# A change to a kernel

A Trainium2 kernel in raw Bass. Each change is traced through the code before it is run; then its result is given, and at the end why.

## The inputs

The reference program's inputs, by name, type and shape:

~~~text
L0_attn_inputs: float32 [8, 512, 128]
L0_attn_wq0: float32 [128, 128]
L0_attn_wq1: float32 [128, 128]
L0_attn_wk0: float32 [128, 128]
L0_attn_wk1: float32 [128, 128]
L0_attn_wv: float32 [128, 128]
L0_attn_wo: float32 [128, 128]
L0_attn_l0: float32 [8]
L0_attn_l1: float32 [8]
L0_attn_l2: float32 [8]
L0_attn_l3: float32 [8]
L0_attn_ln_w: float32 [16, 8]
L0_attn_ln_b: float32 [16, 8]
L0_ffn_gate_w: float32 [128, 4]
L0_ffn_gate_b: float32 [4]
L0_ffn_sw1: float32 [2, 128, 512]
L0_ffn_sb1: float32 [2, 512]
L0_ffn_sw2: float32 [2, 512, 128]
L0_ffn_sb2: float32 [2, 128]
L0_ffn_rw1: float32 [4, 128, 512]
L0_ffn_rb1: float32 [4, 512]
L0_ffn_rw2: float32 [4, 512, 128]
L0_ffn_rb2: float32 [4, 128]
L1_attn_Wq: float32 [128, 128]
L1_attn_bq: float32 [128]
L1_attn_Wk: float32 [128, 128]
L1_attn_bk: float32 [128]
L1_attn_Wv: float32 [128, 128]
L1_attn_bv: float32 [128]
L1_attn_Wo: float32 [128, 128]
L1_attn_bo: float32 [128]
L1_ffn_router_w: float32 [64, 128]
L1_ffn_correction_bias: float32 [64]
L1_ffn_up_w: float32 [64, 128, 64]
L1_ffn_down_w: float32 [64, 64, 128]
L1_ffn_shared_up_w: float32 [128, 256]
L1_ffn_shared_down_w: float32 [256, 128]
L2_attn_ln_w: float32 [128]
L2_attn_ln_b: float32 [128]
L2_attn_Wq: float32 [128, 128]
L2_attn_Wk: float32 [128, 128]
L2_attn_Wv: float32 [128, 256]
L2_attn_conv_q: float32 [128, 4]
L2_attn_conv_k: float32 [128, 4]
L2_attn_conv_v: float32 [256, 4]
L2_attn_Wb: float32 [128, 4]
L2_attn_Wa: float32 [128, 4]
L2_attn_A_log: float32 [4]
L2_attn_dt_bias: float32 [4]
L2_attn_Wg: float32 [128, 256]
L2_attn_norm_w: float32 [64]
L2_attn_Wo: float32 [256, 128]
L2_ffn_gate_w: float32 [128, 8]
L2_ffn_gate_b: float32 [8]
L2_ffn_w1: float32 [8, 128, 512]
L2_ffn_b1: float32 [8, 512]
L2_ffn_w2: float32 [8, 512, 128]
L2_ffn_b2: float32 [8, 128]
L3_attn_Wq: float32 [128, 1024]
L3_attn_Wk: float32 [128, 1024]
L3_attn_Wv: float32 [128, 1024]
L3_attn_Wo: float32 [1024, 128]
L3_attn_bo: float32 [128]
L3_attn_rel_pos_bias: float32 [16, 128]
L3_ffn_w_gate: int32 [384, 128]
L3_ffn_w_up: int32 [384, 128]
L3_ffn_w_down: int32 [128, 384]
~~~

## The kernel

This version passes the check below. Parts that the changes do not touch are left out, as marked.

~~~python
from contextlib import ExitStack, contextmanager
import numpy as np
import concourse.bass as bass
from concourse import mybir
P = 128
D = 128
B, T = 8, 512
NT = B * T // P
QT = T // P
EPS = 1e-5
ALU = mybir.AluOpType
ACT = mybir.ActivationFunctionType
# ... lines 13 to 19 left out
    def sb(self, name, shape, dt=F32):
        return self.ctx.enter_context(self.nc.sbuf_tensor(f"{self.name}_{name}", shape, dt))
    def ps(self, name, shape, dt=F32):
        return self.ctx.enter_context(self.nc.psum_tensor(f"{self.name}_{name}", shape, dt))
    def sem(self, name):
        s = self.ctx.enter_context(self.nc.semaphore(f"{self.name}_{name}"))
        self.sems.append(s)
        return s
@contextmanager
def phase(nc, name):
    with ExitStack() as ctx:
        p = Phase(nc, ctx, name, None)
        yield p
        nums = sorted(s.num for s in p.sems)
        if nums:
            with nc.Block() as block:
                @block.gpsimd
                def _(pool):
                    starts = [n for n in nums if n - 1 not in nums]
                    for a in starts:
                        pool.sem_clear(range(a, next(n for n in range(a, a + len(nums) + 1) if n not in nums)))
# ... lines 41 to 46 left out
        self.eng, self.sem, self.per, self.k = eng, sem, per, 0
# ... lines 48 to 59 left out
def norm_phase(nc, R, name, combine, ahead, second=None, store=None):
# ... lines 61 to 79 left out
            def _(sp):
                ahead(sp)
            @block.gpsimd
            def _(pool):
                nc.gpsimd.memset(half[:, :], -0.5).then_inc(s_half, 1)
                pool.wait_ge(s_half, 1)
                for n in range(B + 1):
                    if n < B:
                        pool.wait_ge(s_var, n + 1)
                        nc.gpsimd.tensor_tensor(rs[:, n], ve[:, n], half[:, :], ALU.pow).then_inc(s_rs, 1)
                    if second and n:
                        pool.wait_ge(s_var2, n)
                        nc.gpsimd.tensor_tensor(rs2[:, n - 1], ve2[:, n - 1], half[:, :], ALU.pow).then_inc(s_rs2, 1)
# ... lines 93 to 207 left out
NH, DH = 16, 8
# ... lines 209 to 238 left out
def project_phase(nc, R, name, M2, early, parts, vtok, arr, qscale=False, mean=None):
    w, bias, extra, s_w = early
    with phase(nc, name) as p:
# ... lines 242 to 245 left out
        ps = p.ps("ps", [P, 2, T])
# ... lines 247 to 267 left out
        NBODY = B // 2
        with nc.Block() as block:
# ... lines 270 to 318 left out
            def _(act):
                act.wait_ge(s_w, 16 * nw)
                def body(i, first, last):
                    at = At(act, i)
                    for u in range(2):
# ... lines 324 to 343 left out
                        nc.scalar.activation(vtok[:, bass.ds((i * 2 + u) * NH, NH), :, :DH],
                                             pvt[:, u].rearrange("p (q h d) -> p h q d", q=QT, h=NH), ACT.Copy).then_inc(s_v, 1)
                        if mean is not None:
                            act.wait_ge(s_mean, at(2, u + 1))
                            nc.scalar.activation(mean["sum"][:, bass.ds((i * 2 + u) * QT, QT), :], pm[:, u, :QT * NH].rearrange("p (q h) -> p q h", h=NH), ACT.Copy).then_inc(s_mcp, 1)
                run_bodies(act, NBODY, body)
            @block.vector
            def _(dve):
                dve.wait_ge(s_w, 16 * nw)
                def body(i, first, last):
                    at = At(dve, i)
                    for u in range(2):
                        for m in range(M2):
                            g = u * M2 + m
                            x, r1 = full[:, g % 2], rest[:, g % 2]
                            pt = part[:, g % 4]
# ... lines 360 to 372 left out
                            nc.vector.tensor_tensor(pt[:, 2], r1, pt[:, 1], ALU.subtract).then_inc(s_split, 1)
                run_bodies(dve, NBODY, body)
def attend_phase(nc, R, name, maps, arr, vtok, heads, lamb=None, negmax=None, aside=None):
    N = B * NH
    UN = 4
    GH = UN // maps
# ... lines 379 to 394 left out
    PER = NP2 // QT
    with phase(nc, name) as p:
# ... lines 397 to 421 left out
        s_st = p.sem("st")
# ... lines 423 to 434 left out
        with nc.Block() as block:
# ... lines 436 to 489 left out
            def _(pe):
# ... lines 491 to 510 left out
                def turn_maxima(at, h, early):
# ... lines 512 to 514 left out
                    if not (early and h < 3):
                        pe.wait_ge(s_st, of(at, 1, h, -2))
                    nc.tensor.transpose(pMT[:IT, :P], mx[:, h % NB], R.ident[:, :]).then_inc(s_mt, 1)
# ... lines 518 to 545 left out
                def turn_results(at, g, early, ahead):
                    pe.wait_ge(s_oT, of(at, 1, g, 1))
                    pe.wait_ge(s_m0, of(at, 1, g, 1 + ahead))
                    if not early:
                        pe.wait_ge(s_st, of(at, 1, g, 0))
# ... lines 551 to 583 left out
            def _(act):
# ... lines 585 to 594 left out
                def results(at, g, early):
# ... lines 596 to 598 left out
                    nc.scalar.activation(oT[:, g % 2], pO[:, :], ACT.Copy).then_inc(s_oT, 1)
# ... lines 600 to 610 left out
            def _(dve):
# ... lines 612 to 631 left out
                def store(at, i, g, k):
# ... lines 633 to 635 left out
                    shape = [P, GH, QT, DH]
# ... lines 637 to 640 left out
                    elif k == 1 and maps == 1:
                        V.tensor_tensor(dst, res[:, :, :, :DH], inv.broadcast_to(shape), ALU.mult).then_inc(s_st, 1)
# ... lines 643 to 647 left out
                    elif maps == 2:
                        V.tensor_tensor(dst, dst, o1[:, :, :, :], ALU.add).then_inc(s_st, 1)
# ... lines 650 to 672 left out
def outproj_phase(nc, R, name, heads, early, mask=None):
    w, extra, s_w, loads = early
    with phase(nc, name) as p:
# ... lines 676 to 686 left out
        s_eps, s_c, s_sq, s_var, s_rs, s_h, s_t, s_hT, s_y, s_out = (
# ... lines 688 to 691 left out
        with nc.Block() as block:
            @block.vector
            def _(dve):
# ... lines 695 to 705 left out
                def scale(n):
                    dve.wait_ge(s_rs, n + 1)
                    V.reciprocal(rs[:, n % 2], rs[:, n % 2])
                    if n >= 4:
                        dve.wait_ge(s_t, n - 3)
# ... lines 711 to 713 left out
                def chosen(n):
                    if n >= 4:
                        dve.wait_ge(s_t, n - 3)
                    m = mask[:, :, n * NH:(n + 1) * NH].rearrange("p q (h o) -> p q h o", o=1).broadcast_to([P, QT, NH, DH])
                    V.tensor_tensor(four(hb[:, n % 4]), src(n), m, ALU.mult).then_inc(s_h, 1)
                def result(n):
                    dve.wait_ge(s_y, n + 1)
                    V.tensor_tensor(R.s[:, n * QT:(n + 1) * QT, :], pY[:, n % 2], extra, ALU.add).then_inc(s_out, 1)
# ... lines 722 to 739 left out
            def _(act):
# ... lines 741 to 750 left out
                def leave(n):
                    act.wait_ge(s_t, n + 1)
# ... lines 753 to 756 left out
                    else:
                        nc.scalar.activation(hT[:, n % 2], pT[:, n % 2], ACT.Copy).then_inc(s_hT, 1)
                def result(n):
                    act.wait_ge(s_y, n + 1)
                    nc.scalar.activation(R.s[:, n * QT:(n + 1) * QT, :], pY[:, n % 2], ACT.Copy).then_inc(s_out, 1)
# ... lines 762 to 781 left out
            def _(pe):
                pe.wait_ge(s_w, loads)
                def turn(n):
# ... lines 785 to 787 left out
                    for q in range(QT):
                        ins = nc.tensor.transpose(pT[:, n % 2, q * P:(q + 1) * P], hb[:, n % 4, q], R.ident[:, :])
                    ins.then_inc(s_t, 1)
                def project(n):
                    pe.wait_ge(s_hT, n + 1)
                    if n >= 2:
                        pe.wait_ge(s_out, n - 1)
# ... lines 795 to 797 left out
                turn(0)
                for n in range(B):
                    if n + 1 < B:
                        turn(n + 1)
                    project(n)
def layer0_attention(nc, R, t, early, out):
    with ExitStack() as ctx:
        keep = lambda name, shape: ctx.enter_context(nc.sbuf_tensor(name, shape, F32))
# ... lines 806 to 808 left out
        with phase(nc, "arr0") as p:
# ... lines 810 to 813 left out
def logits_phase(nc, R, name, early, NE, lg, xT=None, func=ACT.Copy):
    xT = R.xnT if xT is None else xT
    w, b, s_w = early
    with phase(nc, name) as p:
        lT = p.sb("lT", [NE, 2, T])
        pl = p.ps("pl", [P, 2, T])
        pt = p.ps("pt", [P, 2, T])
        s_l, s_lT, s_t, s_lg = p.sem("l"), p.sem("lT"), p.sem("t"), p.sem("lg")
        NBODY = B // 2
        with nc.Block() as block:
            @block.tensor
            def _(pe):
                pe.wait_ge(s_w, 32)
                def body(i, first, last):
# ... lines 828 to 832 left out
                    for u in range(2):
# ... lines 834 to 837 left out
                        for q in range(QT):
                            ins = nc.tensor.transpose(pt[:, u, q * NE:(q + 1) * NE], lT[:, u, q * P:(q + 1) * P], R.ident[:NE, :NE])
                        ins.then_inc(s_t, 1)
                run_bodies(pe, NBODY, body)
            @block.scalar
            def _(act):
                act.wait_ge(s_w, 32)
                def body(i, first, last):
                    at = At(act, i)
                    for u in range(2):
                        act.wait_ge(s_l, at(2, u + 1))
                        if not first:
                            act.wait_ge(s_t, at(2, u - 1))
                        nc.scalar.activation(lT[:, u], pl[:NE, u], ACT.Identity, bias=b[:, :]).then_inc(s_lT, 1)
                    for u in range(2):
                        act.wait_ge(s_t, at(2, u + 1))
                        nc.scalar.activation(lg[:, bass.ds((i * 2 + u) * QT, QT), :],
                                             pt[:, u, :QT * NE].rearrange("p (q e) -> p q e", e=NE), func).then_inc(s_lg, 1)
                run_bodies(act, NBODY, body)
def top2_phase(nc, R, name, lg, NE, lower, wts, normalise, capacity=None, constants=None):
    with phase(nc, name) as p:
# ... lines 859 to 866 left out
        if capacity:
# ... lines 868 to 871 left out
            one = p.sb("one", [P, NT])
# ... lines 873 to 875 left out
        with nc.Block() as block:
            @block.sync
            def _(sp):
                sp.dma_start(lo[:, :], lower).then_inc(s_c, 16)
                if capacity:
                    sp.dma_start(tri[:, 0], constants["upto"]).then_inc(s_c, 16)
                    sp.dma_start(tri[:, 1], constants["ones"]).then_inc(s_c, 16)
            @block.scalar
            def _(act):
                act.wait_ge(s_sub, 1)
                nc.scalar.activation(pr[:, :, :], pr[:, :, :], ACT.Exp).then_inc(s_exp, 1)
            if capacity:
                @block.tensor
                def _(pe):
                    pe.wait_ge(s_c, 48)
                    pe.wait_ge(s_sel, 1)
                    flat = rank[:, :, :].rearrange("p t e -> p (t e)")
                    nc.tensor.matmul(pc[:, 0, :NT * NE], tri[:, 0], flat, start=True, stop=True)
                    nc.tensor.matmul(pc[:, 1, :NT * NE], tri[:, 1], flat, start=True, stop=True).then_inc(s_cnt, 1)
            @block.vector
            def _(dve):
# ... lines 897 to 920 left out
                if capacity:
# ... lines 922 to 924 left out
                    then(nc.vector.memset(one[:, :], 1.0))
                    for e in range(NE):
                        nc.vector.tensor_tensor_scan(run[:, e], one[:, :], tot[:, :, e], 0.0, ALU.mult, ALU.add)
# ... lines 928 to 932 left out
def turn_weights_phase(nc, R, name, wts, NE, wT, b2=None):
    with phase(nc, name) as p:
        st = p.sb("st", [P, 2, QT, NE])
        wt = p.sb("wt", [NE, 2, T])
        b = p.sb("b", [NE, D]) if b2 is not None else None
        pt = p.ps("pt", [P, 2, T])
        pf = p.ps("pf", [P, 2, T])
        s_b, s_st, s_t, s_wt, s_f, s_out = p.sem("b"), p.sem("st"), p.sem("t"), p.sem("wt"), p.sem("f"), p.sem("out")
        NBODY = B // 2
        with nc.Block() as block:
            if b2 is not None:
                @block.sync
                def _(sp):
                    sp.dma_start(b[:, :], b2).then_inc(s_b, 16)
            @block.vector
            def _(dve):
                if b2 is None:
                    nc.vector.memset(R.f[:, :, :], 0.0)
                def body(i, first, last):
                    at = At(dve, i)
                    for u in range(2):
                        n = i * 2 + u
                        if not first:
                            dve.wait_ge(s_t, at(2, u - 1))
                        dve.nop(nofuse=True)
                        nc.vector.tensor_copy(st[:, u], wts[:, bass.ds(n * QT, QT), :]).then_inc(s_st, 1)
                    for u in range(2):
                        n = i * 2 + u
                        if b2 is not None:
                            dve.wait_ge(s_f, at(2, u + 1))
                            dve.nop(nofuse=True)
                            nc.vector.tensor_copy(R.f[:, bass.ds(n * QT, QT), :].rearrange("p q d -> p (q d)"), pf[:, u]).then_inc(s_out, 1)
                run_bodies(dve, NBODY, body)
            @block.scalar
            def _(act):
                def body(i, first, last):
                    at = At(act, i)
                    for u in range(2):
                        act.wait_ge(s_t, at(2, u + 1))
                        if b2 is not None:
                            if not first:
                                act.wait_ge(s_f, at(2, u - 1))
                            nc.scalar.activation(wt[:, u], pt[:NE, u], ACT.Copy).then_inc(s_wt, 1)
                        else:
                            nc.scalar.activation(wT[:NE, bass.ds((i * 2 + u) * T, T)], pt[:NE, u], ACT.Copy).then_inc(s_wt, 1)
                run_bodies(act, NBODY, body)
            @block.tensor
            def _(pe):
                if b2 is not None:
                    pe.wait_ge(s_b, 16)
                def body(i, first, last):
                    at = At(pe, i)
                    for u in range(2):
                        pe.wait_ge(s_st, at(2, u + 1))
                        if not first:
                            pe.wait_ge(s_wt, at(2, u - 1))
                        for q in range(QT):
                            ins = nc.tensor.transpose(pt[:NE, u, q * P:(q + 1) * P], st[:, u, q], R.ident[:, :])
                        ins.then_inc(s_t, 1)
                    for u in range(2):
                        if b2 is not None:
                            pe.wait_ge(s_wt, at(2, u + 1))
                            if not first:
                                pe.wait_ge(s_out, at(2, u - 1))
                            for q in range(QT):
                                ins = nc.tensor.matmul(pf[:, u, q * P:(q + 1) * P], wt[:, u, q * P:(q + 1) * P], b[:, :], start=True, stop=True)
                            ins.then_inc(s_f, 1)
                run_bodies(pe, NBODY, body)
def experts_phase(nc, R, name, NE, w1, b1, w2, wts, U=4):
    with phase(nc, name) as p:
# ... lines 1003 to 1017 left out
        NBODY = NE // 2
        IT = 2 * B
        with nc.Block() as block:
            @block.sync
            def _(sp):
                sp.dma_start(bb[:, :, :], b1).then_inc(s_b, 16)
                def body(i, first, last):
                    at = At(sp, i)
                    for v in range(2):
                        e = i * 2 + v
                        if not first:
                            sp.wait_ge(s_o, at(IT, B * (v - 1)))
                        sp.dma_start(a1[:, v].rearrange("p u f -> p (u f)"), w1[bass.ds(e, 1), :, :].rearrange("o p f -> (o p) f")).then_inc(s_w[v], 16)
                        sp.dma_start(a2[:, v].rearrange("p u f -> p (u f)"), w2[bass.ds(e, 1), :, :].rearrange("o p f -> (o p) f")).then_inc(s_w[v], 16)
                run_bodies(sp, NBODY, body)
            @block.gpsimd
            def _(pool):
                pool.wait_ge(s_b, 16)
                def body(i, first, last):
                    at = At(pool, i)
                    for v in range(2):
                        if not first:
                            pool.wait_ge(s_h, at(IT * U, B * U * (v - 1)))
                        nc.gpsimd.tensor_copy(bs[:, v], bb[:, bass.ds(i * 2 + v, 1), :].rearrange("p o u -> p (o u)")).then_inc(s_bs, 1)
                run_bodies(pool, NBODY, body)
            @block.tensor
            def _(pe):
# ... lines 1045 to 1070 left out
                run_bodies(pe, NBODY, body)
            @block.scalar
            def _(act):
                def body(i, first, last):
                    at = At(act, i)
                    for g in range(IT):
                        v = g // B
                        if g % B == 0:
                            act.wait_ge(s_bs, at(2, v + 1))
                        for u in range(U):
                            k = g * U + u
                            act.wait_ge(s_up, at(IT * U, k + 1))
                            nc.scalar.activation(h[:, u % 2], ph[:, u % 2], ACT.Relu, bias=bs[:, v, u:u + 1]).then_inc(s_h, 1)
                run_bodies(act, NBODY, body)
            @block.vector
            def _(dve):
# ... lines 1087 to 1099 left out
                run_bodies(dve, NBODY, body)
def layer0_gate(nc, R, t, early):
    with ExitStack() as ctx:
        lg = ctx.enter_context(nc.sbuf_tensor("lg0", [P, NT, 4], F32))
        wts = ctx.enter_context(nc.sbuf_tensor("wts0", [P, NT, 6], F32))
        logits_phase(nc, R, "lg_0", early, 4, lg)
        top2_phase(nc, R, "top0", lg, 4, t["lower4"], wts, False)
        with phase(nc, "half0") as p:
            with nc.Block() as block:
                @block.vector
                def _(dve):
# ... lines 1111 to 1117 stand in the diff
        sp_ = p.sb("sp", [P, QT, N])
        sT = p.sb("sT", [P, T])
        m8 = p.sb("m8", [P, 8])
        mk = p.sb("mk", [P, T])
# ... lines 1122 to 1129 stand in the diff
                    ins = nc.vector.scalar_tensor_tensor(
                        out=sp_[:, q].rearrange("p (b h) -> p b h", h=NH),
                        in0=total[:, :, :].rearrange("p (b q) h -> p b q h", q=QT)[:, :, q],
                        scalar=-scale / T, in1=negmax[:, :].rearrange("p (b h q) -> p b h q", h=NH, q=QT)[:, :, :, q],
                        op0=ALU.mult, op1=ALU.subtract)
                ins.then_inc(s_sp, 1)
                dve.wait_ge(s_t, 1)
                nc.vector.tensor_copy(sT[:, :], pT[:, :])
                dve.drain()
                full, more = divmod(count, 8)
# ... lines 1140 to 1144 left out
                        dve.drain()
                    nc.vector.match_replace(sT[:, :], m8[:, :], sT[:, :], GONE)
                    dve.drain()
                nc.vector.tensor_scalar(mk[:, :], sT[:, :], GONE, None, ALU.is_equal).then_inc(s_mk, 1)
                dve.wait_ge(s_m, 1)
                nc.vector.tensor_copy(mask[:, :, :].rearrange("p q n -> p (q n)"), pM[:, :])
            @block.tensor
            def _(pe):
                pe.wait_ge(s_sp, 1)
# ... lines 1154 to 1159 stand in the diff
                ins.then_inc(s_m, 1)
def layer1_attention(nc, R, t, early, out, sc, consts, s_in, comb, cT):
    with ExitStack() as ctx:
        keep = lambda name, shape: ctx.enter_context(nc.sbuf_tensor(name, shape, F32))
        heads = keep("heads1", [P, B * NH * QT, DH])
        vtok = keep("v1", [P, B * NH, QT, DH + 1])
        negmax = keep("negmax", [P, B * NH * QT])
        total = keep("total", [P, B * QT, NH])
        mask = keep("mask1", [P, QT, B * NH])
        parts = nc.dram_tensor("parts1", (2, B * NH, 1, 3, DH, T), BF16).ap()
        with phase(nc, "arr1") as p:
            arr = Arrivals(p, 1, parts, R.ext1, t["gain1"])
# ... lines 1172 to 1179 stand in the diff
    NE, G = 64, 8
    CH = 4
    cb, lo = consts
    with phase(nc, name) as p:
        sf = p.sb("sf", [P, CH, NE])
        hi1 = p.sb("hi1", [P, CH * G, 4])
        lo1 = p.sb("lo1", [P, CH * G, 4])
        hi2 = p.sb("hi2", [P, CH * G, 2])
        lo2 = p.sb("lo2", [P, CH * G, 2])
# ... lines 1189 to 1204 left out
        def step(dve, i, k):
# ... lines 1206 to 1252 left out
                V.tensor_tensor(ms[:, :, :], sf[:, :, :], sc[:, bass.ds(i * CH, CH), :], ALU.mult)
            elif k == 19:
                V.reduce_sum(sm[:, :, 0], ms[:, :, :], AX.X)
            elif k == 20:
                V.tensor_scalar(sm[:, :, :], sm[:, :, :], 1e-20, None, ALU.add)
            elif k == 21:
                V.reciprocal(sm[:, :, :], sm[:, :, :])
            elif k == 22:
                V.tensor_tensor(ms[:, :, :], ms[:, :, :], sm[:, :, :].broadcast_to([P, CH, NE]), ALU.mult)
# ... lines 1262 to 1301 stand in the diff
    SLOTS = 2 * B // PER
    HALF_P = P // 2
    with phase(nc, name) as p:
        a = p.sb("a", [P, 2, 2, P])
        c = p.sb("c", [P, SLOTS, PER * T])
        r = p.sb("r", [P, RING, T])
        m = p.sb("m", [P, RING, T])
        h = p.sb("h", [P, RING, T])
        ph = p.ps("ph", [P, RING, T])
        po = p.ps("po", [P, RING, T])
# ... lines 1312 to 1319 left out
        NBODY = NPAIR // 2
        IT = 2 * B
        with nc.Block() as block:
            @block.sync
            def _(sp):
                def body(i, first, last):
# ... lines 1326 to 1333 left out
                    for n in range(SLOTS):
# ... lines 1335 to 1337 left out
                        for k in range(2):
                            src = cT[bass.ds((i * 2 + v) * 2 + k, 1), part * PER * T:(part + 1) * PER * T]
# ... lines 1340 to 1343 left out
                run_bodies(sp, NBODY, body)
            @block.gpsimd
            def _(pool):
                def body(i, first, last):
                    at = At(pool, i)
                    for g in range(IT):
                        pool.wait_ge(s_r, at(IT, g + 1))
                        pool.wait_ge(s_m, at(IT, g + 1))
                        if not (first and g < RING):
                            pool.wait_ge(s_o, at(IT, g + 1 - RING))
                        nc.gpsimd.tensor_tensor(h[:, g % RING], m[:, g % RING], r[:, g % RING], ALU.mult).then_inc(s_h, 1)
                run_bodies(pool, NBODY, body)
            @block.tensor
            def _(pe):
# ... lines 1358 to 1382 left out
                run_bodies(pe, NBODY, body)
            @block.scalar
            def _(act):
                def body(i, first, last):
                    at = At(act, i)
                    for g in range(IT):
                        act.wait_ge(s_up, at(IT, g + 1))
                        if not (first and g < RING):
                            act.wait_ge(s_h, at(IT, g + 1 - RING))
                        nc.scalar.activation(r[:, g % RING], ph[:, g % RING], ACT.Relu).then_inc(s_r, 1)
                run_bodies(act, NBODY, body)
            @block.vector
            def _(dve):
# ... lines 1396 to 1420 left out
                run_bodies(dve, NBODY, body)
def layer3_gate(nc, R, t):
    U = 3
    with phase(nc, "glu") as p:
# ... lines 1425 to 1432 left out
        NBODY = B // 2
        IT = 2 * U
        with nc.Block() as block:
            @block.sync
            def _(sp):
                sp.dma_start(wi[:, :, :, :].rearrange("p k u f -> p (k u f)"), t["w3"]).then_inc(s_in, 16)
            @block.scalar
            def _(act):
                def body(i, first, last):
                    at = At(act, i)
                    for k in range(IT):
                        act.wait_ge(s_up, at(IT, k + 1))
                        if not (first and k < 2):
                            act.wait_ge(s_h, at(IT, k - 1))
                        nc.scalar.activation(g[:, k % 2], pg[:, k % 2], ACT.Silu).then_inc(s_g, 1)
                run_bodies(act, NBODY, body)
            @block.tensor
            def _(pe):
# ... lines 1451 to 1475 left out
                run_bodies(pe, NBODY, body)
            @block.vector
            def _(dve):
# ... lines 1479 to 1499 left out
                run_bodies(dve, NBODY, body)
def layer3_attention(nc, R, t):
    PAIRS, DW = 8, 64
    IR = 2 * QT
    ROWS = PAIRS * IR
# ... lines 1505 to 1510 left out
    with phase(nc, "att3") as p:
# ... lines 1512 to 1518 left out
        S = p.sb("S", [P, RING, T])
# ... lines 1520 to 1541 left out
        s_t = p.sem("t")
# ... lines 1543 to 1555 left out
        with nc.Block() as block:
            @block.sync
            def _(sp):
# ... lines 1559 to 1561 left out
                def body(i, first, last):
                    at = At(sp, i)
                    for m in range(PAIRS):
# ... lines 1565 to 1570 left out
                        if not begin:
                            sp.wait_ge(s_mx, at(ROWS, IR * (m - 1)))
# ... lines 1573 to 1594 left out
            def _(pe):
# ... lines 1596 to 1609 left out
                def scores(at, t_, first):
# ... lines 1611 to 1613 left out
                    if not (first and t_ < 2):
                        pe.wait_ge(s_mx, at(ROWS, 2 * t_ - 2))
# ... lines 1616 to 1620 left out
                def turn(at, r, first):
                    j = split(r)[2]
                    pe.wait_ge(s_n, at(ROWS, r + 1))
                    if not (first and r < 2):
                        wait_copy(pe, at, r - 2)
                    for k in range(j + 1):
                        ins = nc.tensor.transpose(pT[:, r % 2, k * P:(k + 1) * P], E[:, r % IR, k * P:(k + 1) * P], R.ident[:, :])
                    ins.then_inc(s_t, 1)
# ... lines 1629 to 1651 left out
                def body(i, first, last):
                    at = At(pe, i)
                    if first:
# ... lines 1655 to 1661 left out
                        turn(at, 0, True)
                        turn(at, 1, True)
                    for s in range(STEPS):
# ... lines 1665 to 1676 left out
                        if not (last and s + 1 >= STEPS):
                            turn(at, 2 * s + 2, first)
                            turn(at, 2 * s + 3, first)
# ... lines 1680 to 1686 left out
            def _(act):
                def leave(at, k, m, first):
# ... lines 1689 to 1696 left out
                    nc.scalar.activation(dst, pA[:, :], ACT.Copy).then_inc(s_pc, 1)
                def expo(at, r, first):
                    u, h, j = split(r)
                    act.wait_ge(s_mx, at(ROWS, r + 1))
                    if not (first and r < IR):
                        act.wait_ge(s_t, at(ROWS, r + 1 - IR))
# ... lines 1703 to 1705 left out
                def copy(at, r, first):
                    j = split(r)[2]
                    act.wait_ge(s_t, at(ROWS, r + 1))
                    if not (first and r < RING):
                        act.wait_ge(s_o, at(STEPS, r // 2 - 1))
                    nc.scalar.activation(WT[:, r % RING, :width(j)], pT[:, r % 2, :width(j)], ACT.Copy).then_inc(s_wa, 1)
                def outputs(at, m, first_item):
# ... lines 1713 to 1715 left out
                    nc.scalar.activation(oT[:, :], pO[:, :], ACT.Copy).then_inc(s_oc, 1)
# ... lines 1717 to 1745 left out
            def _(dve):
# ... lines 1747 to 1749 left out
                def extreme(at, r, first):
# ... lines 1751 to 1755 left out
                    if not (first and r < RING):
                        dve.wait_ge(s_e, at(ROWS, r + 1 - RING))
# ... lines 1758 to 1762 left out
                def invert(at, t_, first):
                    u, _, j = split(2 * t_)
                    dve.wait_ge(s_e, at(ROWS, 2 * t_ + 2))
                    nc.vector.reciprocal(rz[:, u, 2 * j:2 * j + 2], Z[:, u, 2 * j:2 * j + 2]).then_inc(s_r, 1)
                def copy(at, r, first):
                    j = split(r)[2]
                    dve.wait_ge(s_t, at(ROWS, r + 1))
# ... lines 1770 to 1805 left out
HALF = B // 2
# ... lines 1807 to 1842 left out
def conv_phase(nc, R, name, early, q, k, v, aside):
# ... lines 1844 to 1846 left out
    with phase(nc, name) as p:
# ... lines 1848 to 1853 left out
        s_fold, s_mv, s_mq, s_raw, s_qk, s_conv, s_silu, s_turn, s_v = (
            p.sem(n) for n in ("fold", "mv", "mq", "raw", "qk", "conv", "silu", "turn", "v"))
        place = lambda j: j // 2 + j % 2 * HALF
        seq = lambda a, j: a[:, place(j) * T:(place(j) + 1) * T]
        with nc.Block() as block:
# ... lines 1859 to 1878 left out
            def _(act):
                def copy(c):
# ... lines 1881 to 1883 left out
                    nc.scalar.activation(raw[:, c % 2, PAD:], pv[:, c % 2], ACT.Copy).then_inc(s_raw, 1)
                def silu(c):
                    act.wait_ge(s_conv, c + 1)
                    if c >= 2:
                        act.wait_ge(s_turn, c - 1)
# ... lines 1889 to 1901 left out
            def _(dve):
# ... lines 1903 to 1917 left out
                def turn(c):
# ... lines 1919 to 1921 left out
                    nc.vector.transpose(vt[:, c % 2], vy[:, c % 2]).then_inc(s_turn, 1)
# ... lines 1923 to 1930 left out
            def _(pool):
                for c in range(NV):
                    aside(pool, c)
                    pool.wait_ge(s_turn, c + 1)
                    i, u, m = c // 4, c // 2 % 2, c % 2
                    dst = v[u][:, i * (NC2 * HV // D):(i + 1) * (NC2 * HV // D), :].rearrange("p n (c d) -> p (n c) d", d=HV)
                    nc.gpsimd.tensor_copy(dst[:, :, m * 32:(m + 1) * 32], vt[:, m].rearrange("p (c i) -> p c i", i=C)).then_inc(s_v, 1)
def unit_phase(nc, R, name, q, k, early, aside):
    N, PARTS = 2 * B, 2
    PER = N // PARTS
    ROWS = PER * H2
    to, back, sc = early
    with phase(nc, name) as p:
# ... lines 1944 to 1949 left out
        with nc.Block() as block:
            @block.gpsimd
            def _(pool):
                for n in range(N, 2 * N):
                    aside(pool, n)
            @block.scalar
            def _(act):
                def square(n):
                    if n >= 4:
                        act.wait_ge(s_ss, n - 3)
                    nc.scalar.activation(sq[:, n % 4], part(n), ACT.Square).then_inc(s_sq, 1)
                def root(h):
                    act.wait_ge(s_ss, (h + 1) * PER)
                    nc.scalar.activation(rt[:, h], ss[:ROWS, h], ACT.Sqrt, bias=sc[:, 1:2], scale=sc[:, 0:1]).then_inc(s_rt, 1)
                for h in range(PARTS):
                    for n in range(PER):
                        square(h * PER + n)
                    root(h)
            @block.tensor
            def _(pe):
                for n in range(N):
                    pe.wait_ge(s_sq, n + 1)
                    nc.tensor.matmul(ss[:ROWS, n // PER], to[:, n % PER], sq[:, n % 4], start=(n % PER == 0), stop=(n % PER == PER - 1)).then_inc(s_ss, 1)
                for n in range(N):
                    if n % PER == 0:
                        pe.wait_ge(s_inv, n // PER + 1)
                    if n >= 4:
                        pe.wait_ge(s_un, n - 3)
                    nc.tensor.matmul(pB[:, n % 4], back[:, n % PER], rt[:, n // PER], start=True, stop=True).then_inc(s_B, 1)
            @block.vector
            def _(dve):
                def inverse(h):
                    dve.wait_ge(s_rt, h + 1)
                    nc.vector.reciprocal(rt[:, h], rt[:, h]).then_inc(s_inv, 1)
                for h in range(PARTS):
                    inverse(h)
                for n in range(N):
                    dve.wait_ge(s_B, n + 1)
                    nc.vector.tensor_tensor(part(n), pB[:, n % 4], part(n), ALU.mult).then_inc(s_un, 1)
def chunks_phase(nc, R, name, ab, q, k, kd, inv, at_, last_g, cs, bd, own, s_c):
# ... lines 1990 to 1993 left out
    with phase(nc, name) as p:
# ... lines 1995 to 2015 left out
        s_T, s_Lm, s_Y, s_Yc, s_Z = ([p.sem(f"{n}{v}") for v in range(2)] for n in ("T", "Lm", "Y", "Yc", "Z"))
# ... lines 2017 to 2029 left out
        with nc.Block() as block:
            @block.tensor
            def _(pe):
# ... lines 2033 to 2054 left out
                def turn(g):
# ... lines 2056 to 2072 left out
            def _(act):
# ... lines 2074 to 2091 left out
                def leave(g):
# ... lines 2093 to 2099 left out
                    nc.scalar.activation(brow[:, g % 2], pR[:, 0], ACT.Copy).then_inc(s_ev, 1)
# ... lines 2101 to 2199 left out
def recur_phase(nc, R, name, q, k, kd, inv, at_, last_g, v, own, s_own, gather):
    with phase(nc, name) as p:
        GW = HALF * HV
        st = p.sb("st", [P, 4, 5, HALF, 2, C])
        S = p.sb("S", [P, 2, 2, HALF, HV])
# ... lines 2205 to 2213 left out
        s_st = p.sem("st")
# ... lines 2215 to 2218 left out
        NBODY = NC2 // 2
# ... lines 2220 to 2223 left out
        both = lambda a: a.rearrange("p b (o i) -> p b o i", o=1).broadcast_to([P, HALF, 2, C])
        mine = own[:, :].rearrange("p (o a i) -> p o a i", o=1, i=1).broadcast_to([P, HALF, 2, C])
        with nc.Block() as block:
            @block.gpsimd
            def _(pool):
                pool.wait_ge(s_own, 48)
                def body(i, first, last):
                    at = At(pool, i)
                    for n in range(IT):
# ... lines 2233 to 2237 left out
                        ins.then_inc(s_st, 1)
# ... lines 2239 to 2243 left out
            def _(pe):
# ... lines 2245 to 2252 left out
                def body(i, first, last):
# ... lines 2254 to 2256 left out
                    for cc in range(2):
                        begin = first and cc == 0
                        for g in range(2):
                            n = cc * 2 + g
                            pe.wait_ge(s_st, at(IT, n + 1))
                            if not begin:
                                pe.wait_ge(s_S, at(IT, n - 1))
                            small(w4(pA[:, g]), st[:, n, 0], S[:, g, cc]).then_inc(s_A, 1)
                        for g in range(2):
# ... lines 2266 to 2268 left out
                            small(w4(pU[:, g]), st[:, n, 3], Rr[:, g]).then_inc(s_U, 1)
                        for g in range(2):
                            n = cc * 2 + g
                            pe.wait_ge(s_Uc, at(IT, n + 1))
                            small(w4(pS[:, g]), st[:, n, 2], U[:, g]).then_inc(s_Sd, 1)
# ... lines 2274 to 2351 left out
def output2_phase(nc, R, name, o, wg, nw, wo, xn, y_all, xr, moe, rows, old, gather, begun, s_get):
    SPAN = NC2 * HV // D
    PARTS = HALF
    with phase(nc, name) as p:
# ... lines 2356 to 2361 left out
        on = p.sb("on", [P, 2, T])
# ... lines 2363 to 2366 left out
        py = p.ps("py", [P, 2, T])
# ... lines 2368 to 2373 left out
        with nc.Block() as block:
            @block.sync
            def _(sp):
                for dst, part in ((wgs[:, :, :], wg), (wos[:, :, :], wo), (nws[:, :], nw)):
                    sp.dma_start(dst, part).then_inc(s_w, 16)
                for j in range(B):
                    sp.dma_start(seq(xr, j), xn[:, place(j) * QT:(place(j) + 1) * QT, :].rearrange("p n d -> p (n d)")).then_inc(s_xr[j // 2], 16)
                for n in range(PARTS):
                    sp.wait_ge(s_on, 2 * n + 1)
                    sp.dma_start(R.x[:, n * SPAN:(n + 1) * SPAN, :], old[:, n * SPAN:(n + 1) * SPAN, :]).then_inc(s_x, 16)
                sp.wait_ge(s_x, 16 * PARTS)
            @block.gpsimd
            def _(pool):
                for m in range(begun, 2 * NT):
                    gather(m)
# ... lines 2389 to 2439 left out
            def _(dve):
# ... lines 2441 to 2443 left out
                def total(j):
# ... lines 2445 to 2485 left out
def choose_phase(nc, R, name, lg, NE, t, capacity, wj, put, get, parking, early, NA, la):
    HOLD = NE * capacity
    with phase(nc, name) as p:
# ... lines 2489 to 2500 left out
        one = p.sb("one", [P, NT])
# ... lines 2502 to 2504 left out
        pt = p.ps("pt", [P, 2, T])
        aw, ab, s_aw = early
        s_l, s_lT, s_t, s_la = p.sem("l"), p.sem("lT"), p.sem("t"), p.sem("la")
# ... lines 2508 to 2514 left out
            def _(sp):
                for dst, src in ((lo[:, :], t["lower8"]), (tri[:, 0], t["upto"]), (tri[:, 1], t["ones"]),
                                 (base[:, 0], t["base2"]), (dump[:, :, 0], t["dump2"])):
                    sp.dma_start(dst, src).then_inc(s_c, 16)
                parking(sp)
# ... lines 2520 to 2610 left out
def packed_experts_phase(nc, R, name, NE, CAP, w1, b1, w2, b2, xin, yout, s_in, n_in, behind, decaying):
    U, Q, RING = 4, CAP // P, 3
    HW = CAP // 2
    with phase(nc, name) as p:
# ... lines 2615 to 2622 left out
        pt = p.ps("pt", [P, 2 * T])
# ... lines 2624 to 2626 left out
        s_t, s_xT, s_up, s_h, s_o, s_y = (p.sem(k) for k in ("t", "xT", "up", "h", "o", "y"))
        s_st = [p.sem("st0"), p.sem("st1")]
        rows = lambda a, e: a[e * CAP:(e + 1) * CAP, :].rearrange("(q p) d -> p q d", p=P)
        with nc.Block() as block:
# ... lines 2631 to 2656 left out
            def _(pe):
                def turn(e):
# ... lines 2659 to 2709 left out
            def _(dve):
                decaying[1](dve)
                for e in range(NE):
                    dve.wait_ge(s_w[e % RING], 80 * (e // RING + 1))
                    dve.wait_ge(s_o, e + 1)
                    if e >= 2:
                        dve.wait_ge(s_st[e % 2], 16 * (e // 2))
                    nc.vector.tensor_tensor(y[:, e % 2], po[:, :CAP].rearrange("p (q d) -> p q d", d=D),
                                            br[:, e % RING].rearrange("p (o d) -> p o d", o=1).broadcast_to([P, Q, D]), ALU.add).then_inc(s_y, 1)
NE2, CAP2 = 8, 640
def layer2_attention(nc, R, t, moe, gate, early, al, s_al):
    with ExitStack() as ctx:
        keep = lambda name, shape: ctx.enter_context(nc.sbuf_tensor(name, shape, F32))
# ... lines 2723 to 2735 left out
        with phase(nc, "park") as p:
            s_out, s_w, s_f, s_to = p.sem("out"), p.sem("w"), p.sem("f"), p.sem("to")
# ... lines 2738 to 2750 left out
                def _(sp):
                    sp.wait_ge(s_out, 32)
                    sp.wait_ge(s_w, 32)
                    sp.wait_ge(s_f, 16)
                    sp.wait_ge(s_to, 48)
# ... lines 2756 to 2808 left out
def layer1(nc, R, t, before):
    with phase(nc, "pre1") as p:
# ... lines 2811 to 2813 left out
        scores, comb = p.sb("scores", [P, NT, 64]), p.sb("comb", [P, NT, 64])
        cT = nc.dram_tensor("weights1", (68, B * T), F32).ap()
# ... lines 2816 to 2839 left out
        R.xn2T = ctx.enter_context(nc.sbuf_tensor("xn2T", [P, B * T], F32))
# ... lines 2841 to 2862 left out
def layout(inp):
# ... lines 2864 to 2876 left out
    pos, one = np.arange(T), np.ones(T)
# ... lines 2878 to 2885 left out
        e, _, ff = w1.shape
# ... lines 2887 to 2929 left out
    one = np.eye(32, dtype=np.float32).reshape(8, H2, 32)
# ... lines 2931 to 2949 left out
        R = Resident()
        def keep(name, shape, dt=F32):
            return ctx.enter_context(nc.sbuf_tensor(name, shape, dt))
        R.x = keep("x", [P, NT, D])
        R.xnT = keep("xnT", [P, B * T])
        R.s = keep("s", [P, NT, D])
        R.f = keep("f", [P, NT, D])
        R.ident = keep("ident", [P, P])
        R.lam, R.ln2 = keep("lam", [P, 1]), keep("ln2", [P, 2])
        R.ext0 = nc.dram_tensor("ext0_b", (7, 2, T), BF16).ap()
        R.ext1 = nc.dram_tensor("ext1_b", (3, 2, T), BF16).ap()
        R.masks = nc.dram_tensor("masks_b", (P, 3, P), BF16).ap()
        R.moe = Packed()
        R.moe.xin = nc.dram_tensor("moe_in", (NE2 * CAP2 + 2 * B * T, D), F32).ap()
        R.moe.yout = nc.dram_tensor("moe_out", (NE2 * CAP2 + 1, D), F32).ap()
# ... lines 2965 to 2971 left out
def load_phase(nc, R, t):
    with phase(nc, "load") as p:
# ... lines 2974 to 2979 left out
        s_in, s_l, s_dot, s_e, s_c, s_cb, s_out = (p.sem(k) for k in ("in", "l", "dot", "e", "c", "cb", "out"))
# ... lines 2981 to 3000 left out
            def _(dve):
                dve.wait_ge(s_c, 48)
                nc.vector.tensor_copy(b0[:, :, :], x0[:, :, :]).then_inc(s_cb, 1)
                nc.vector.tensor_copy(b1[:, :, :], x1[:, :, :]).then_inc(s_cb, 1)
                nc.vector.tensor_copy(mb[:, :, :], mk[:, :, :]).then_inc(s_cb, 1)
                dve.wait_ge(s_l, 64)
                nc.vector.tensor_tensor(pr[:, :, :], l[:, 0::2], l[:, 1::2], ALU.mult)
                dve.drain()
                nc.vector.reduce_sum(dot[:, :], pr[:, :, :], AX.X).then_inc(s_dot, 1)
                dve.wait_ge(s_e, 1)
                nc.vector.tensor_scalar(e[:, :], e[:, :], 0.8, None, ALU.subtract)
                dve.drain()
                nc.vector.tensor_tensor(R.lam[:, :], e[:, 0:1], e[:, 1:2], ALU.add)
            @block.scalar
            def _(act):
                act.wait_ge(s_dot, 1)
                nc.scalar.activation(e[:, :], dot[:, :], ACT.Exp).then_inc(s_e, 1)
def final_phase(nc, R, out):
    with phase(nc, "final") as p:
        ex = p.sb("ex", [P, 2, T])
        s_exp, s_dve, s_y, s_out = p.sem("exp"), p.sem("dve"), p.sem("y"), p.sem("out")
# ... lines 3022 to 3024 left out
            def _(act):
                for n in range(B):
                    if n >= 2:
                        act.wait_ge(s_dve, 2 * (n - 1))
                    nc.scalar.activation(ex[:, n % 2], R.f[:, n * QT:(n + 1) * QT, :].rearrange("p a d -> p (a d)"),
                                         ACT.Silu).then_inc(s_exp, 1)
            @block.vector
            def _(dve):
                c = Chain(dve, s_dve, 2)
                for n in range(B):
                    c.step(n)
                    e = ex[:, n % 2]
                    s, x = (a[:, n * QT:(n + 1) * QT, :].rearrange("p a d -> p (a d)") for a in (R.s, R.x))
                    dve.wait_ge(s_exp, n + 1)
                    c.link(nc.vector.tensor_tensor(e, e, s, ALU.mult))
                    c.did(nc.vector.tensor_tensor(x, e, x, ALU.add))
            @block.sync
            def _(sp):
                for n in range(B):
                    sp.wait_ge(s_dve, 2 * (n + 1))
                    sp.dma_start(od[:, n * QT:(n + 1) * QT, :], R.x[:, n * QT:(n + 1) * QT, :]).then_inc(s_out, 16)
                sp.wait_ge(s_out, 16 * B)
# ... lines 3047 to 3061 left out
~~~

## The check

Each version is built for the chip and then run in the instruction-level simulator with its race detector on. The run must end, and the outputs must be finite and agree with the reference within bounds. A version can fail by a data race, a semaphore race, a deadlock, NaN or inf, wrong values, a read of memory that it has not written, or a refusal by the build. The simulator fills memory that was never written with NaN and refuses most reads of bytes that still belong to an earlier tile.

## Change 1, to the kernel above

~~~diff
--- before.py
+++ after.py
@@ -1111,7 +1111,7 @@
                     nc.vector.memset(wts[:, :, 4:6], 0.5)
         turn_weights_phase(nc, R, "turn0", wts, 6, None, b2=t["b2_0"])
         experts_phase(nc, R, "ex0", 6, t["w1_0"], t["b1_0"], t["w2_0"], wts)
-def pick_phase(nc, R, name, negmax, total, count, mask):
+def pick_phase(nc, R, name, negmax, total, count, mask, comb, NE, cT, s_out):
     with phase(nc, name) as p:
         N = B * NH
         GONE = -3.0e38
@@ -1122,8 +1122,29 @@
         pT = p.ps("pT", [P, T])
         pM = p.ps("pM", [P, T])
         s_sp, s_t, s_mk, s_m = p.sem("sp"), p.sem("t"), p.sem("mk"), p.sem("m")
+        wt = p.sb("wt", [cT.shape[0], B * T])
+        pW = p.ps("pW", [P, 2, T])
+        s_one, s_turn, s_wt = p.sem("one"), p.sem("turn"), p.sem("wt")
         scale = DH ** -0.5
         with nc.Block() as block:
+            @block.gpsimd
+            def _(pool):
+                nc.gpsimd.memset(wt[NE:, :], 1.0).then_inc(s_one, 1)
+                pool.drain()
+                nc.gpsimd.memset(R.f[:, :, :], 0.0)
+            @block.sync
+            def _(sp):
+                for n in range(B):
+                    sp.wait_ge(s_wt, n + 1)
+                    sp.dma_start(cT[:NE, n * T:(n + 1) * T], wt[:NE, n * T:(n + 1) * T]).then_inc(s_out, 16)
+                sp.wait_ge(s_one, 1)
+                sp.dma_start(cT[NE:, :], wt[NE:, :]).then_inc(s_out, 16)
+                sp.wait_ge(s_out, 16 * (B + 1))
+            @block.scalar
+            def _(act):
+                for n in range(B):
+                    act.wait_ge(s_turn, n + 1)
+                    nc.scalar.activation(wt[:NE, n * T:(n + 1) * T], pW[:NE, n % 2], ACT.Copy).then_inc(s_wt, 1)
             @block.vector
             def _(dve):
                 for q in range(QT):
@@ -1154,6 +1175,12 @@
                 for q in range(QT):
                     ins = nc.tensor.transpose(pT[:, q * P:(q + 1) * P], sp_[:, q], R.ident[:, :])
                 ins.then_inc(s_t, 1)
+                for n in range(B):
+                    if n >= 2:
+                        pe.wait_ge(s_wt, n - 1)
+                    for q in range(QT):
+                        ins = nc.tensor.transpose(pW[:NE, n % 2, q * P:(q + 1) * P], comb[:, n * QT + q], R.ident[:, :])
+                    ins.then_inc(s_turn, 1)
                 pe.wait_ge(s_mk, 1)
                 for q in range(QT):
                     ins = nc.tensor.transpose(pM[:, q * P:(q + 1) * P], mk[:, q * P:(q + 1) * P], R.ident[:, :])
@@ -1172,8 +1199,8 @@
             project_phase(nc, R, "proj1", 2, early, parts, vtok, arr, mean={"sum": total})
             with routing(nc, "route", sc, consts, s_in, comb) as step:
                 attend_phase(nc, R, "att1", 1, arr, vtok, heads, negmax=negmax, aside=step)
-        spread_phase(nc, R, "spread", comb, 64, cT)
-        pick_phase(nc, R, "pick", negmax, total, int(0.6 * 256), mask)
+        with phase(nc, "spread") as p:
+            pick_phase(nc, R, "pick", negmax, total, int(0.6 * 256), mask, comb, 64, cT, p.sem("out"))
         outproj_phase(nc, R, "out1", heads, out, mask=mask)
 @contextmanager
 def routing(nc, name, sc, consts, s_in, comb):
@@ -1262,40 +1289,6 @@
             elif k == 23:
                 V.tensor_scalar(comb[:, bass.ds(i * CH, CH), :], ms[:, :, :], 2.5, None, ALU.mult)
         yield step
-def spread_phase(nc, R, name, comb, NE, cT):
-    ROWS = cT.shape[0]
-    with phase(nc, name) as p:
-        st = p.sb("st", [P, 2, QT, NE])
-        wt = p.sb("wt", [ROWS, B * T])
-        pt = p.ps("pt", [P, 2, T])
-        s_one, s_st, s_t, s_wt, s_out = p.sem("one"), p.sem("st"), p.sem("t"), p.sem("wt"), p.sem("out")
-        NBODY = B // 2
-        with nc.Block() as block:
-            @block.sync
-            def _(sp):
-                sp.wait_ge(s_one, 1)
-                sp.dma_start(cT[NE:, :], wt[NE:, :]).then_inc(s_out, 16)
-                for n in range(B):
-                    sp.wait_ge(s_wt, n + 1)
-                    sp.dma_start(cT[:NE, n * T:(n + 1) * T], wt[:NE, n * T:(n + 1) * T]).then_inc(s_out, 16)
-                sp.wait_ge(s_out, 16 * (B + 1))
-            @block.vector
-            def _(dve):
-                nc.vector.memset(wt[NE:, :], 1.0).then_inc(s_one, 1)
-                nc.vector.memset(R.f[:, :, :], 0.0)
-            @block.tensor
-            def _(pe):
-                for n in range(B):
-                    if n >= 2:
-                        pe.wait_ge(s_wt, n - 1)
-                    for q in range(QT):
-                        ins = nc.tensor.transpose(pt[:NE, n % 2, q * P:(q + 1) * P], comb[:, n * QT + q], R.ident[:, :])
-                    ins.then_inc(s_t, 1)
-            @block.scalar
-            def _(act):
-                for n in range(B):
-                    act.wait_ge(s_t, n + 1)
-                    nc.scalar.activation(wt[:NE, n * T:(n + 1) * T], pt[:NE, n % 2], ACT.Copy).then_inc(s_wt, 1)
 def pairs_phase(nc, R, name, NPAIR, w1, w2, cT):
     RING, AHEAD = 4, 3
     PER = 2
~~~

### Trace

**1. Hunks, in order.**
- The `pick_phase` signature gains `comb, NE, cT, s_out`.
- Setup adds `wt` of [cT.shape[0], B*T], `pW` of [P, 2, T] and the semaphores `s_one, s_turn, s_wt`.
- New queue bodies: gpsimd sets `wt[NE:]` and `R.f`; sync issues 9 DMAs into `cT`; scalar copies `pW` into `wt`.
- The tensor body gains 8 groups of 4 transposes of `comb` into `pW`, between the `s_t` increment and `pe.wait_ge(s_mk, 1)`.
- In `layer1_attention`, the `spread_phase` call goes, and `pick_phase` runs inside `phase(nc, "spread")`, which owns `p.sem("out")`.
- The definition of `spread_phase` is removed.

**2. Names and shapes.** `cT` is `dram_tensor("weights1", (68, B * T), F32).ap()`, so `cT.shape[0]` is 68 and `wt` is [68, 4096] fp32. With NE = 64, `wt[NE:]` is partitions 64 to 67 and `cT[NE:]` is 4 rows, so the shapes match. The buffer and a semaphore both carry the name "pick_wt". The removed phase built the same pair from `p.sb("wt", ...)` and `p.sem("wt")`, and `turn_weights_phase` still does, so the builder evidently takes this pair. The pick block previously had only vector and tensor bodies, so no body is registered twice. `wt`, `pW` and the new loop variables shadow nothing used later.

**3. Space.** `wt` takes 4096 × 4 = 16 KiB per partition. Pick held `sp_` 2 KiB, `sT` 2 KiB, `mk` 2 KiB and a small `m8`; it now holds about 22 KiB. The removed phase held `st` 2 × 4 × 64 × 4 = 2 KiB plus `wt` 16 KiB = 18 KiB among the same surrounding buffers. Growth over that is about 4 KiB. The full total cannot be formed because the enclosing weights are left out. The printed part is four residents at 16 KiB, heads 16, `v1` 18, three 2 KiB arrays, scores and comb 8 each: about 120 KiB, or 142 with pick. That is far from the roughly 208 KiB usable. PSUM: `pT` one bank, `pM` one, `pW` two, so 4 of 8.

**4. Tensor loop by hand.** At n = 0, four transposes of `comb[:, q]` ([128, 64]) give [64, 128] blocks at columns 0, 128, 256, 384 of `pW[:64, 0]`; all 512 columns are written, and the last instruction raises `s_turn` to 1. n = 1 fills bank 1. At n = 2 the wait is `s_wt >= 1`, which is the Act copy of n = 0 out of bank 0. At n = 5 it is `s_wt >= 4`, the copy of n = 3 from bank 1. At n = 7 it is `s_wt >= 6`, the copy of n = 5. Every reuse follows its reader. The Trainium skill's PSUM page states that matmuls start and complete in program order, so an increment on the fourth transpose covers the first three.

**5. Does Act meet PE, or DVE meet PE, in one bank?** Act reads bank n % 2 after `s_turn >= n + 1`; PE next writes that bank at n + 2 behind `s_wt >= n + 1`. Meanwhile PE writes the other bank. DVE reads `pT` after `s_t >= 1`, in its own 2 KiB bank, and PE never writes `pT` again. `pM` is written after `s_mk` and read after `s_m`. The transposes' clearing of written-bits stays in `pW`'s banks, and nothing accumulates there. No pair of engines shares a bank unordered.

**6. Can the longer PE stream deadlock?** PE waits first on `s_sp`, raised by DVE without needing PE. It then needs only `s_wt`, from Act, which needs only `s_turn`, from PE two trips earlier. DVE meanwhile needs `s_t`, incremented before the new loop, and reaches `s_mk` without the new loop. Then PE meets `s_mk >= 1` and raises `s_m`. SP needs `s_wt` up to 8 and `s_one` 1, both delivered. The graph has no cycle.

**7. Act and DMA on `wt`.** Trip n writes columns n·512 to n·512 + 511 of partitions 0 to 63, once only, so no write-after-read exists. SP at n = 0 waits `s_wt >= 1`, at n = 4 waits 5, at n = 7 waits 8, and reads precisely that slice. Act's queue is strict FIFO and is `s_wt`'s only incrementer, so a count of n + 1 means trips 0 to n. The row DMA waits `s_one >= 1`, attached to the memset of partitions 64 to 67. Every byte sent is written first, and the destinations in `cT` are disjoint.

**8. Counting `s_out`.** Nine DMAs add 16 each: 144. The only wait is `16 * (B + 1)` = 144. The DMA page warns against intermediate counts on a semaphore shared by several transfers; here the threshold is the full sum, so it cannot be met early. The clear belongs to the outer "spread" phase: it is issued in that phase's own Block after `yield`, so after pick's block, in which SP waited for 144, and after pick's own clear block. The outer `nums` holds one number; the range formula gives just that one. Pick's seven semaphores stay in its own list, so neither phase clears the other's.

**9. Pool body.** Memset on Pool of SBUF from partition 64 is plain SBUF work with no PSUM operand, and SBUF operands are fp32-aligned. The second memset writes `R.f`, disjoint from `wt`, with a drain in between. Does pick touch `R.f` elsewhere? DVE reads `total`, `negmax`, `pT`, `sT`, `mk`, `pM`; PE reads `sp_`, `comb`, `mk`, `R.ident`; Act reads `pW`. None reads `R.f`. The zeroing used to happen one phase earlier, with only pick between, so its consumer still sees zeros. Port sharing with DVE blocks for an instruction only, by the SBUF page, and affects time rather than order.

**10. Inputs moved.** `comb` is written by the routing steps (`k == 23`) on DVE under `attend_phase`, whose block and the `routing` context close before pick starts; the old reader stood at the same place. `negmax` and `total` are unchanged. `cT`'s consumer `pairs_phase` follows the whole attention function, and SP's final wait holds pick's block until the data has landed. The old `st` buffer was never used by the removed body, and `s_st` had no wait, so no producer went missing with them.

**11. Weighing.** No fault was found. The riskiest new access is PE rewriting `pW[:, n % 2]` while Act copies it out; `pe.wait_ge(s_wt, n - 1)` closes it. The next is `s_out` outliving pick's semaphores, closed by `sp.wait_ge(s_out, 16 * (B + 1))` inside the inner block. Residual doubt lies in left-out callers and the unformed space total. The version is expected to pass.

Verdict before the run: it passes the check (chance of passing: 92 in 100).

### Result

The version passed the check. It also gave the right result on a Trainium2 chip.

## Why change 1 passed

A near version failed with a data race:

~~~text
RaceCondition: Serialization hazard (Pool instruction with Q7 core 0 writing SBUF partitions 64-79 then Pool instruction with Q7 core 4 writing SBUF partitions 64-79): the earlier instruction is Pool instruction #704 and engine Pool is only synchronized with Pool instructions through #703 when the current instruction issues; two Q7 cores both reading, or both writing, the same 16 SBUF partitions at the same time can corrupt data and hang the Pool engine (seen on trn2 hardware). Make the Pool engine wait for the earlier instruction's completion before it issues the current one.
Earlier instruction:
[cut]
~~~

From that version to this one:

~~~diff
--- before.py
+++ after.py
@@ -1131,4 +1131,5 @@
             def _(pool):
                 nc.gpsimd.memset(wt[NE:, :], 1.0).then_inc(s_one, 1)
+                pool.drain()
                 nc.gpsimd.memset(R.f[:, :, :], 0.0)
             @block.sync
~~~

The riskiest spot is the new Pool body. `nc.gpsimd.memset(wt[NE:, :], 1.0)` starts at partition 64, so Q7 core 0 serves partitions 64-79 (four of them, 64 to 67, are written). `nc.gpsimd.memset(R.f[:, :, :], 0.0)` starts at 0, so core 4 serves 64-79. The bytes are disjoint, but two different cores would write the same 16 partitions.

The near version lacks only `pool.drain()` between these two lines. Its message names core 0 and then core 4 on 64-79 and says Pool is synchronized only through #703, while the earlier instruction is #704. The two memsets are the matching pair.

The rule comes from the message: two cores writing the same 16 partitions at once can corrupt data and hang the engine, so Pool must wait for completion. The Trainium skill's GPSIMD page adds that consecutive Pool instructions are no barrier between Q7 cores, and its PSUM page says a drain waits until the engine is fully idle. `pool.drain()` supplies that wait; `.then_inc(s_one, 1)` alone is awaited by `sp`, not by Pool.

In the kernel before the change both memsets were `nc.vector` instructions, so no Q7 pair existed. The chip gave the right result with the drain; the near version on a chip is not run.

The trace in hindsight. Step 9 touched the deciding place, but only partly: it noted "with a drain in between" and relied on `R.f` being "disjoint from `wt`", without seeing that two Q7 cores would share partitions 64-79. Step 11 ranked the `pW` reuse as riskiest and omitted this pair. Step 9's list of reads has a slip: the printed DVE lines write `mk` rather than read it, and they read `m8`, which the list omits; neither is `R.f`, so its conclusion stands. The clean run settles the doubts over space and left-out callers, for the simulator and this chip run. Step 6's claim that DVE reaches `s_mk` unaided, and step 10's order of `pairs_phase`, rested on left-out lines.

To carry over. When memsets move from the Vector engine to Pool, compare the start partitions of neighbouring Pool instructions: if different Q7 cores serve the same 16 partitions, Pool needs a completion wait or drain between them even though the bytes are disjoint.
